# Transformer layer: cross-attention, grouped-query attention over selected cache blocks, gated feed-forward

A Trainium2 kernel in raw Bass, and a series of changes to it. Each change is traced through the code, then its result is given.

The kernel runs one layer in hand-synchronised blocks, among them `cross_attention`, `rotated_keys`, `grouped_attention` and `feed_forward`, each with one instruction stream per engine and named semaphores as the only order between engines. Most large products are formed from a high `F32R` part and a low remainder, the scalar engine or Pool writing the high part and the vector engine the difference. In `cross_attention`, `place_keys` stacks `c_high`, `c_low` and `c_high` again into `c_t` by DMA, and `s_ct` counts those copies. In `grouped_attention`, `head` walks 32 heads in 8 groups of 4: scores, exponentials, Pool scaling, transposed probabilities, then `mix`, which accumulates probabilities times values in `psum[:, 6, :]`. Slot `ST` of `probs_t[0]` holds the 64 new keys, with the high part in rows 0 to 63 and the low part in rows 64 to 127.

## The inputs

The reference program's inputs, by name, type and shape:

~~~text
x: float32 [8, 64, 512]
ctx_4096: float32 [8, 1601, 512]
L0_xattn_Wq_d: float32 [512, 64]
L0_xattn_W_qk: float32 [64, 512]
L0_xattn_Wkv_d: float32 [512, 32]
L0_xattn_Wv_u: float32 [32, 512]
L0_attn_freqs_cos: float32 [1, 64]
L0_attn_freqs_sin: float32 [1, 64]
L0_attn_wq: float32 [4096, 512]
L0_attn_wk: float32 [1024, 512]
L0_attn_wv: float32 [1024, 512]
L0_attn_wo: float32 [512, 4096]
L0_attn_k_cache: float32 [128, 32, 8, 128]
L0_attn_v_cache: float32 [128, 32, 8, 128]
L0_attn_block_idx: int32 [16]
L0_ffn_w1: float32 [1792, 512]
L0_ffn_mean_w1: float32 [1792, 512]
L0_ffn_w2: float32 [512, 1792]
L0_ffn_mean_w2: float32 [512, 1792]
L0_ffn_w3: float32 [1792, 512]
L0_ffn_mean_w3: float32 [1792, 512]
~~~

## The kernel

This version passes the check below. Parts that the changes do not touch are left out, as marked.

~~~python
from contextlib import ExitStack
import concourse.bass as bass
from concourse import mybir
F32 = mybir.dt.float32
F32R = mybir.dt.float32r
I32 = mybir.dt.int32
ALU = mybir.AluOpType
ACT = mybir.ActivationFunctionType
AX = mybir.AxisListType
P = 128
BANK = 512
BATCH, SEQ, DIM = 8, 64, 512
TOK = BATCH * SEQ
TT = TOK // P
DC = DIM // P
EPS = 1e-5
XH, LQ, LKV, XHD = 16, 64, 32, 32
NCTX = 1601
FULL = NCTX // P
TAIL = NCTX - FULL * P
KT = FULL + 1
XQ = XH * SEQ
QTILES = XQ // P
GROUPS = P // LKV
PER_GROUP = FULL // GROUPS
MAIN = PER_GROUP * P
SHIFT = 3 * LKV
STACK = SHIFT + 1
OW = XHD + 1
XSCALE = float(LKV) ** -0.5
NH, NKV, HD = 32, 8, 128
REP = NH // NKV
BLOCK, NBLK, TOPK = 32, 128, 16
NSEL = TOPK * BLOCK
ST = NSEL // P
KEYS = NSEL + SEQ
HALF = KEYS // 2
GSCALE = float(HD) ** -0.5
INTER = 1792
CH = INTER // P
SLOTS = 3
PASSES = ((0, 0), (0, 1), (1, 0))
WSIZE = INTER * DIM
PIECE = WSIZE // P // BATCH
def wait(eng, sem, count):
    if isinstance(count, int) and count <= 0:
        return
    eng.wait_ge(sem, count)
def stand_alone(eng, core):
    eng.wait_ge(core.first_stage, 1)
class Core:
    def __init__(self, nc, ctx, arg, out):
        self.nc, self.ctx, self.arg, self.out = nc, ctx, arg, out
        self.psum = ctx.enter_context(nc.psum_tensor("psum", [P, 8, BANK], F32))
# ... lines 55 to 58 left out
        self.abs_sum = self.sb("abs_sum", [P, BATCH, 3])
        self.cache = self.sb("cache", [P, 2, ST, NKV * HD])
        self.cache_in = self.sem("cache_in")
        self.ctx_in = [self.sem(f"ctx_in{i}") for i in range(2)]
        self.first_stage = self.sem("first_stage_reached")
    def sb(self, name, shape, dt=F32, ctx=None):
        return (ctx or self.ctx).enter_context(self.nc.sbuf_tensor(name, shape, dt))
    def sem(self, name, ctx=None):
        return (ctx or self.ctx).enter_context(self.nc.semaphore(name))
# ... lines 68 to 84 left out
    def turned(self, j):
        return self.core.psum[:, self.first_bank + j, :].rearrange("p (c t) -> p c t", c=DC)
# ... lines 87 to 100 left out
    def root(self, act):
        act.wait_ge(self.s_var, 1)
        act.activation(self.rstd[:, :], self.rstd[:, :], ACT.Sqrt).then_inc(self.s_root, 1)
# ... lines 104 to 166 left out
            def _(pe):
                pe.wait_ge(s_mask, 3)
                norm.turn(pe)
# ... lines 170 to 215 left out
def load_context(core, ctx_t, sp, b, par):
    ctx = core.arg["ctx"]
    sp.dma_start(ctx_t[par][:, :, :],
                 ctx[bass.ds(b, 1)].rearrange("a p c n -> p (a c) n")).then_inc(core.ctx_in[par], 16)
# ... lines 220 to 230 left out
def load_kv_weights(core, kv, sp, g):
    for k, name in enumerate(("wk", "wv")):
        sp.dma_start(kv["by_feature"][:, g, k, :], core.arg[name][g]).then_inc(kv["in"][g], 16)
def load_query_weight(core, qo, sp, g, i):
    sp.dma_start(qo["wq"][:, i, :], core.arg["wq"][bass.ds(g * REP + i, 1)].rearrange("a p c -> (a p) c")
                 ).then_inc(qo["wq_in"][i], 16)
def load_output_weight(core, qo, sp, g, i):
    sp.dma_start(qo["wo"][:, i, :], core.arg["wo"][bass.ds(g * REP + i, 1)].rearrange("a p c -> (a p) c")
                 ).then_inc(qo["wo_in"][i], 16)
def load_ffn_weights(core, ffn, sp, c, par):
    raw, done = ffn["raw"][par], ffn["in"][par]
    for k, pair in enumerate((("w1", "mean_w1"), ("w3", "mean_w3"), ("w2", "mean_w2"))):
        for i, name in enumerate(pair):
            sp.dma_start(raw[:, k, i, :], core.arg[name][c * P:(c + 1) * P, :]).then_inc(done, 16)
# ... lines 245 to 255 left out
            @block.tensor
            def _(pe):
                for c in range(DC):
                    mm = pe.matmul(core.psum[0:LQ, 4, :], w["wq_d"][:, c, :], xn_t[:, c, :],
                                   start=(c == 0), stop=(c == DC - 1))
                mm.then_inc(s_cq, 1)
                pe.wait_ge(s_cq_sb, 1)
                for h in range(XH):
                    wait(pe, s_lo, h - 3)
                    wait(pe, s_hi, h - 3)
                    pe.matmul(core.psum[0:2 * LKV, h % 4, :], w["w_qk"][:, h, :, :], cq_t[:, :],
                              start=True, stop=True).then_inc(s_q, 1)
            @block.scalar
            def _(act):
                act.wait_ge(s_cq, 1)
                act.activation(cq_t[:, :], core.psum[0:LQ, 4, :], ACT.Copy).then_inc(s_cq_sb, 1)
                for h in range(XH):
                    act.wait_ge(s_q, h + 1)
                    act.activation(qt[0:2 * LKV, :, h, :],
                                   core.psum[0:2 * LKV, h % 4, :].rearrange("p (b n) -> p b n", b=BATCH),
                                   ACT.Copy).then_inc(s_hi, 1)
            @block.vector
            def _(dve):
                for h in range(XH):
                    dve.wait_ge(s_hi, h + 1)
                    dve.tensor_tensor(qt[2 * LKV:SHIFT, :, h, :],
                                      core.psum[0:LKV, h % 4, :].rearrange("p (b n) -> p b n", b=BATCH),
                                      qt[0:LKV, :, h, :],
                                      ALU.subtract).then_inc(s_lo, 1)
                dve.wait_ge(s_lo, XH)
PIECES = 4
PIECE_KEYS = (402, 400, 400, 400)
PIECE_AT = (0, 402, 802, 1202)
assert sum(PIECE_KEYS) == NCTX + 1
MAXIMA = PIECES * QTILES
UNITS = (KT + 1) // 2
DENS = UNITS // 2
SCORE_BANK = (0, 2)
U_BANK, DEN_BANK = 4, 5
RING = 6
C_COPIES = 3 * (GROUPS + 1)
DEN_AT = {3: 0, 5: 1, 6: 2}
ABS_AT = {3: 0, 4: 1, 5: 2}
def ring_of(lead, prep):
    if lead is None and prep is None:
        kinds = ("",) * UNITS
    elif lead is None:
        kinds = ("c", "n") + ("",) * (UNITS - 2)
    elif prep is None:
        kinds = ("mmmm", "mmmmm", "mmmmmm", "mmmmmm", "mmmmmm", "mmmmm", "")
    elif lead == 0:
        kinds = ("mmmmmm", "mmmmmm", "mmmmc", "mmmmn", "mmmmmm", "mmmmmm", "")
    else:
        kinds = ("cmmmm", "nmmmmm", "mmmmmm", "mmmmmm", "mmmmmm", "mmmmm", "")
    ring, n, i = [], 0, 0
    for unit in kinds:
        row = []
        for kind in unit:
            row.append((n, kind, i if kind == "m" else prep))
            n, i = n + 1, i + (kind == "m")
        ring.append(row)
    return ring
STEPS = [(s if s >= 0 else None, s + 1 if 0 <= s + 1 < BATCH else None, s + 2 if s + 2 < BATCH else None)
         for s in range(-2, BATCH)]
def rows_of(t):
    return P if t < FULL else TAIL
def tiles_of(u):
    return range(2 * u, min(2 * u + 2, KT))
def cross_attention(core, w, own):
    nc, arg, psum = core.nc, core.arg, core.psum
    ctx_t = w["ctx_t"]
    index = core.sb("index", [1, TOPK], I32, ctx=own)
    c_parts = core.sb("c_parts", [P, MAIN + TAIL], ctx=own)
    c_high = core.sb("c_high", [P, MAIN + TAIL], F32R, ctx=own)
    c_low = core.sb("c_low", [P, MAIN + TAIL], F32R, ctx=own)
    max_part = core.sb("max_part", [P, QTILES, PIECES], ctx=own)
    probs = [core.sb(f"probs{i}", [P, XQ], ctx=own) for i in range(4)]
    sums = [core.sb(f"prob_sums{i}", [P, XQ], ctx=own) for i in range(4)]
    u_all = core.sb("u_all", [P, 2, BANK], ctx=own)
    rden = core.sb("rden", [P, XH // 2], ctx=own)
    mixed = core.sb("mixed", [P, XH, XHD], ctx=own)
# ... lines 337 to 368 left out
    def prob_buffer(b, t):
        return probs[(KT * b + t) % 4]
    def units_done(b, t):
        g = KT * b + t - 4
        return (g // KT) * UNITS + (g % KT) // 2 + 1 if g >= 0 else 0
    def pairs_summed(b, t):
        g = KT * b + t - 4
        return (g // KT) * (UNITS - 1) + min((g % KT) // 2 + 1, UNITS - 1) if g >= 0 else 0
    with nc.Block() as block:
        @block.sync
        def _(sp):
            def load_pieces(b):
                wait(sp, s_abs, 3 * b)
                for k, pair in enumerate(wnames):
                    for i, n in enumerate(pair):
                        sp.dma_start(w_raw[:, k, i, :], flat[n][:, b * PIECE:(b + 1) * PIECE]).then_inc(s_raw, 16)
            def place_keys(b):
# ... lines 386 to 388 left out
                for row, part in ((0, c_high), (LKV, c_low), (2 * LKV, c_high)):
                    for g in range(GROUPS):
                        sp.dma_start(c_t[row:row + LKV, b % 3, g * MAIN:(g + 1) * MAIN].bitcast(F32),
                                     part[g * LKV:(g + 1) * LKV, 0:MAIN].bitcast(F32)).then_inc(s_ct, 16)
# ... lines 393 to 409 left out
            def difference(b, k):
                pool.wait_ge(s_raw, 96 * (b + 1))
                pool.tensor_tensor(w_raw[:, k, 0, :], w_raw[:, k, 0, :], w_raw[:, k, 1, :],
                                   ALU.subtract).then_inc(s_diff, 1)
            def add_pair(b, u):
                pool.wait_ge(s_exp, KT * b + 2 * u + 2)
                wait(pool, s_den, DENS * b + 1 if u >= 4 else DENS * b)
                pool.tensor_tensor(sums[u % 4][:, :], prob_buffer(b, 2 * u)[:, :], prob_buffer(b, 2 * u + 1)[:, :],
                                   ALU.add).then_inc(s_add, 1)
# ... lines 419 to 425 left out
        def _(pe):
# ... lines 427 to 433 left out
            def compress(b, bank):
                pe.wait_ge(s_ctx[b % 2], 16 * (b // 2 + 1))
                for c in range(DC):
                    for g in range(GROUPS):
                        pe.matmul(psum[g * LKV:(g + 1) * LKV, bank, 0:MAIN], w["wkv_d"][:, c, :],
                                  ctx_t[b % 2][:, c, g * MAIN:(g + 1) * MAIN], start=(c == 0), stop=(c == DC - 1))
# ... lines 440 to 443 left out
            def natural(b, bank):
                pe.wait_ge(s_cp, b + 1)
                for i in range(PER_GROUP):
                    pe.transpose(psum[:, bank, i * P:(i + 1) * P], c_parts[:, i * P:(i + 1) * P], core.ident[:, :])
                pe.transpose(psum[0:TAIL, bank, MAIN:MAIN + LKV], c_parts[0:LKV, MAIN:MAIN + TAIL],
                             core.ident[0:LKV, 0:LKV]).then_inc(s_nat, 1)
            def max_scores(b, i, bank):
                piece, qt = divmod(i, QTILES)
                if i == 0:
                    pe.wait_ge(s_ct, 16 * C_COPIES * (b + 1))
                width = PIECE_KEYS[piece]
                pe.matmul(psum[:, bank, 0:width],
# ... lines 456 to 458 left out
            def turn_max(b):
                pe.wait_ge(s_neg, b + 1)
                for qt in range(QTILES):
                    mm = pe.transpose(psum[0:STACK, RING + qt // 4, (qt % 4) * P:(qt % 4 + 1) * P], max_row[:, qt, :],
                                      core.ident[:, :])
                mm.then_inc(s_mt, 1)
# ... lines 465 to 474 left out
            def values(b, u):
                tiles = tiles_of(u)
                pe.wait_ge(s_exp, KT * b + tiles[-1] + 1)
                if u == 0:
                    pe.wait_ge(s_cnat, b + 1)
                    wait(pe, s_mix, b)
                for half in range(2):
                    cols = slice(half * BANK, (half + 1) * BANK)
                    for odd, t in enumerate(tiles):
                        at = 2 * LKV * half + LKV * odd
                        mm = pe.matmul(psum[at:at + LKV, U_BANK, :], c_nat[0:rows_of(t), b % 3, t, :],
                                       prob_buffer(b, t)[0:rows_of(t), cols],
                                       start=(u == 0), stop=(t + 2 >= KT))
                    if len(tiles) == 1:
                        t, at = tiles[0], 2 * LKV * half + LKV
                        mm = pe.matmul(psum[at:at + LKV, DEN_BANK, :], ones[0:rows_of(t), :],
                                       prob_buffer(b, t)[0:rows_of(t), cols], start=False, stop=False)
                mm.then_inc(s_pv, 1)
            def denominators(b, k):
# ... lines 494 to 503 left out
            def mix(b):
                pe.wait_ge(s_u, 2 * (b + 1))
                pe.wait_ge(s_d, 2 * (b + 1))
                for j in range(XH // 2):
                    for half in range(2):
                        mm = pe.matmul(psum[half * SEQ:(half + 1) * SEQ, U_BANK, j * OW:(j + 1) * OW],
                                       u_all[:, half, j * SEQ:(j + 1) * SEQ], wv_u[:, half * (XH // 2) + j, :],
                                       start=True, stop=True)
                mm.then_inc(s_o, 1)
# ... lines 513 to 558 left out
        def _(act):
# ... lines 560 to 567 left out
            def compressed(b, bank):
# ... lines 569 to 574 left out
                act.wait_ge(s_cp, b + 1)
                wait(act, s_ct, 16 * C_COPIES * b)
                act.activation(c_high[:, 0:MAIN], c_parts[:, 0:MAIN], ACT.Copy)
                act.activation(c_high[0:LKV, MAIN:MAIN + TAIL], c_parts[0:LKV, MAIN:MAIN + TAIL],
                               ACT.Copy).then_inc(s_chi, 1)
            def shift_row(b):
                act.wait_ge(s_mt, b + 1)
                act.activation(q_t[SHIFT:STACK, b, :, :].rearrange("p (a h) n -> p a (h n)", a=2),
                               psum[SHIFT:STACK, RING:RING + 2, :], ACT.Copy).then_inc(s_shift, 1)
            def copy_den(b):
                act.wait_ge(s_den, DENS * (b + 1))
                wait(act, s_o, b)
                for half in range(2):
                    act.activation(u_all[2 * LKV:P, half, :], psum[half * 2 * LKV:(half + 1) * 2 * LKV, DEN_BANK, :],
                                   ACT.Copy).then_inc(s_d, 1)
# ... lines 590 to 601 left out
        def _(dve):
# ... lines 603 to 610 left out
            def negate_max(b):
                dve.wait_ge(s_max, MAXIMA * (b + 1))
                wait(dve, s_mt, b)
                dve.tensor_reduce(max_row[:, :, SHIFT], max_part[:, :, :], AX.X, ALU.max,
                                  negate=True).then_inc(s_neg, 1)
            def compressed_low(b):
                dve.wait_ge(s_chi, b + 1)
                wait(dve, s_ct, 16 * C_COPIES * b)
                dve.tensor_tensor(c_low[:, 0:MAIN], c_parts[:, 0:MAIN], c_high[:, 0:MAIN], ALU.subtract)
                dve.tensor_tensor(c_low[0:LKV, MAIN:MAIN + TAIL], c_parts[0:LKV, MAIN:MAIN + TAIL],
                                  c_high[0:LKV, MAIN:MAIN + TAIL], ALU.subtract).then_inc(s_clo, 1)
            def place_values(b, bank):
                dve.wait_ge(s_nat, b + 1)
                wait(dve, s_pv, UNITS * (b - 2))
                dve.tensor_copy(c_nat[:, b % 3, 0:FULL, :].rearrange("p (g i) l -> p i g l", g=GROUPS),
                                psum[:, bank, 0:MAIN].rearrange("p (i g l) -> p i g l", i=PER_GROUP, g=GROUPS))
                dve.tensor_copy(c_nat[0:TAIL, b % 3, FULL, :],
                                psum[0:TAIL, bank, MAIN:MAIN + LKV]).then_inc(s_cnat, 1)
            def abs_sum(b, k):
                dve.wait_ge(s_diff, 3 * b + k + 1)
                dve.tensor_reduce(core.abs_sum[:, b:b + 1, k], w_raw[:, k, 0, :], AX.X, ALU.add,
                                  apply_absolute_value=True).then_inc(s_abs, 1)
# ... lines 633 to 638 left out
            def update_x(b):
                rows = slice((b % 2) * SEQ, (b % 2 + 1) * SEQ)
                out = psum[:, U_BANK, 0:XH // 2 * OW].rearrange("p (h w) -> p h w", h=XH // 2)
                dve.wait_ge(s_o, b + 1)
                dve.reciprocal(rden[:, :], out[:, :, XHD]).then_inc(s_rd, 1)
                dve.wait_ge(s_rd, b + 1)
                for half in range(2):
                    at = slice(half * SEQ, (half + 1) * SEQ)
                    mm = dve.tensor_tensor(mixed[rows, half * (XH // 2):(half + 1) * (XH // 2), :],
                                           out[at, :, 0:XHD],
                                           rden[at, :].unsqueeze(2).to_broadcast([SEQ, XH // 2, XHD]), ALU.mult)
                mm.then_inc(s_mix, 1)
                dve.wait_ge(s_mix, b + 1)
# ... lines 652 to 680 left out
def rotated_keys(core, own, norm, kv, qo, xe, k_high, k_low, v_new):
# ... lines 682 to 692 left out
    def new_key_bank(g):
        return g % 2
    def new_value_bank(g):
        return 3 + g % 2
    def selected_bank(g):
        return (7, 2)[g % 2]
    def selected_keys(g):
        return slice(g * KEYS, g * KEYS + NSEL)
    def new_keys(g):
        return slice(g * KEYS + NSEL, (g + 1) * KEYS)
    with nc.Block() as block:
        @block.sync
        def _(sp):
            for g in range(NKV):
                load_kv_weights(core, kv, sp, g)
            for i in range(REP):
                load_query_weight(core, qo, sp, 0, i)
                load_output_weight(core, qo, sp, 0, i)
        @block.tensor
        def _(pe):
            def rotate_back(g):
                wait(pe, s_lo, g - 1)
                pe.matmul(psum[:, selected_bank(g), :].rearrange("p (n k) -> p n k", n=TOPK), core.rope[:, :],
                          selected[:, :, g, :], start=True, stop=True).then_inc(s_back, 1)
            def new_token(g):
                pe.wait_ge(s_w[g], 32)
                wait(pe, s_nlo, g - 1)
                for c in range(DC):
                    mm = pe.matmul(psum[:, new_key_bank(g), 0:SEQ], kv_t[:, g, 0, c * P:(c + 1) * P], xe[:, c, :],
                                   start=(c == 0), stop=(c == DC - 1))
                mm.then_inc(s_new, 1)
# ... lines 724 to 726 left out
                for c in range(DC):
                    mm = pe.matmul(psum[0:SEQ, new_value_bank(g), 0:P], xe[:, c, :], kv_t[:, g, 1, c * P:(c + 1) * P],
                                   start=(c == 0), stop=(c == DC - 1))
                mm.then_inc(s_vnew, 1)
# ... lines 731 to 740 left out
        def _(act):
            def high(g):
                act.wait_ge(s_back, g + 1)
                act.activation(k_high[:, selected_keys(g)], psum[:, selected_bank(g), :], ACT.Copy,
                               scale=GSCALE).then_inc(s_hi, 1)
# ... lines 746 to 749 left out
            for g in range(NKV):
                act.wait_ge(s_new, g + 1)
                act.activation(k_high[:, new_keys(g)], psum[:, new_key_bank(g), 0:SEQ], ACT.Copy,
                               scale=core.turn_square[:, 0:1]).then_inc(s_nhi, 1)
                act.wait_ge(s_vnew, g + 1)
                for rows in (slice(0, SEQ), slice(SEQ, 2 * SEQ)):
                    copied = act.activation(v_new[rows, g, :], psum[0:SEQ, new_value_bank(g), 0:P], ACT.Copy)
                copied.then_inc(s_vsb, 1)
                if g + 2 < NKV:
                    high(g + 2)
        @block.vector
        def _(dve):
            def low(g):
                dve.wait_ge(s_hi, g + 1)
                dve.scalar_tensor_tensor(out=k_low[:, selected_keys(g)], in0=psum[:, selected_bank(g), :], scalar=GSCALE,
                                         in1=k_high[:, selected_keys(g)], op0=ALU.mult,
                                         op1=ALU.subtract).then_inc(s_lo, 1)
            norm.normalise(dve)
            for g in range(2):
                low(g)
            norm.low_parts(dve)
            for g in range(NKV):
                dve.wait_ge(s_nhi, g + 1)
                dve.scalar_tensor_tensor(out=k_low[:, new_keys(g)], in0=psum[:, new_key_bank(g), 0:SEQ],
                                         scalar=core.turn_square[:, 0:1], in1=k_high[:, new_keys(g)], op0=ALU.mult,
                                         op1=ALU.subtract).then_inc(s_nlo, 1)
                if g + 2 < NKV:
                    low(g + 2)
            dve.wait_ge(s_lo, NKV)
            dve.wait_ge(s_nlo, NKV)
QUERY_PARTS = ((range(0, 3), range(3, 4), range(4, 5), range(5, 3 * DC)),
               (range(0, 2), range(2, 3), range(3, 4), range(4, 3 * DC)))
def turn_bank(qt):
    return 4 + qt % 2
def grouped_attention(core, own, qo, ffn, xh, xl, k_high, k_low, v_sel, v_new):
    nc, arg, psum = core.nc, core.arg, core.psum
    wq_nat, wo_nat, wq_in, wo_in = qo["wq"], qo["wo"], qo["wq_in"], qo["wo_in"]
    wq_t = [core.sb(f"wq_t_{s}", [P, DC, HD], F32R, ctx=own) for s in ("high", "low")]
    wo_t = [core.sb(f"wo_t_{s}", [P, REP, DIM], F32R, ctx=own) for s in ("high", "low")]
    q_t = [core.sb(f"query_t_{s}", [P, TOK], F32R, ctx=own) for s in ("high", "low")]
    value = [core.sb(f"value_{s}", [P, ST + 1, HD], F32R, ctx=own) for s in ("high", "low")]
    probs = core.sb("head_probs", [P, TT, KEYS], ctx=own)
    probs_t = [core.sb("probs_t_high", [P, ST + 1, TOK], F32R, ctx=own),
               core.sb("probs_t_low", [P, ST, TOK], F32R, ctx=own)]
    mixed_t = [core.sb(f"mixed_t_{s}", [P, REP, TOK], F32R, ctx=own) for s in ("high", "low")]
    neg_max = core.sb("neg_max", [P, TT], ctx=own)
    den = core.sb("den", [P, TT], ctx=own)
    rden = core.sb("inverse_den", [P, TT], ctx=own)
    names = {
        "wqh": "query_weight_high_done", "wql": "query_weight_low_done", "woh": "output_weight_high_done",
        "wol": "output_weight_low_done", "xo": "output_tile_added", "q": "queries_done", "qh": "queries_high_done", "ql": "queries_low_done",
        "s": "head_scores_done", "max": "head_max_done", "exp": "head_probs_done", "rd": "head_den_inverted",
        "norm": "head_probs_scaled", "pt": "head_probs_turned", "th": "turned_high_done", "tl": "turned_low_done",
        "tailh": "tail_high_done", "taill": "tail_low_done", "vz": "value_low_rest_zeroed", "vh": "value_high_done", "vl": "value_low_done", "pv": "head_mix_done",
        "ah": "mix_high_done", "al": "mix_low_done", "o": "output_tile_done",
    }
    s = {k: core.sem(v, own) for k, v in names.items()}
    def has_weight(g, i):
        return not isinstance(g, int) or REP * g + i < NH - 2
    def run(eng, head):
        for i in range(REP):
            head(0, i, True, i > 0, True)
        with eng.Fori(1, NKV - 1) as g:
            for i in range(REP):
                head(g, i, True, True, True)
        for i in range(REP):
            head(NKV - 1, i, True, True, i < REP - 1)
        head(NKV, 0, False, True, False)
    with nc.Block() as block:
        @block.sync
        def _(sp):
            load_ffn_weights(core, ffn, sp, 0, 0)
            with sp.Fori(1, NKV) as g:
                for i in range(REP):
                    wait(sp, s["wql"], REP * (g - 1) + i + 1)
                    load_query_weight(core, qo, sp, g, i)
                    stand_alone(sp, core)
                    wait(sp, s["wol"], REP * (g - 1) + i + 1)
                    load_output_weight(core, qo, sp, g, i)
        @block.tensor
        def _(pe):
            def queries(products):
                for k in products:
                    (a, b), c = PASSES[k // DC], k % DC
                    mm = pe.matmul(psum[:, 7, :], wq_t[a][:, c, :], (xh, xl)[b][:, c, :],
                                   start=(k == 0), stop=(k == 3 * DC - 1))
                if products[-1] == 3 * DC - 1:
                    mm.then_inc(s["q"], 1)
            def score(g, n, qt):
                wait(pe, s["exp"], TT * n + qt - 1)
                if qt == 0:
                    pe.wait_ge(s["ql"], n + 1)
                for half in range(2):
                    bank = 2 * (qt % 2) + half
                    keys = bass.ds(g * KEYS + half * HALF, HALF)
                    for step, (a, b) in enumerate(PASSES):
                        mm = pe.matmul(psum[:, bank, 0:HALF], q_t[a][:, qt * P:(qt + 1) * P],
                                       (k_high, k_low)[b][:, keys], start=(step == 0), stop=(step == 2))
                mm.then_inc(s["s"], 1)
            def turn_probs(g, i, qt):
                last = REP * g + i - 1
                bank = psum[:, turn_bank(qt), :]
                pe.wait_ge(s["norm"], TT * last + qt + 1)
                wait(pe, s["tl"], TT * last + qt - 1)
                if i == 1 and qt < 2:
                    wait(pe, s["xo"], TT * (g - 1) + qt + 3)
                if qt == 0:
                    wait(pe, s["al"], last)
                for t in range(ST):
                    pe.transpose(bank[:, t * P:(t + 1) * P], probs[:, qt, t * P:(t + 1) * P], core.ident[:, :])
                pe.transpose(psum[0:SEQ, 6, qt * P:(qt + 1) * P], probs[:, qt, NSEL:KEYS],
                             core.ident[:, :]).then_inc(s["pt"], 1)
            def mix(last):
                pe.wait_ge(s["taill"], last + 1)
                pe.wait_ge(s["th"], TT * (last + 1))
                for t in range(ST):
                    pe.matmul(psum[:, 6, :], value[0][:, t, :], probs_t[0][:, t, :], start=(t == 0), stop=False)
                pe.matmul(psum[:, 6, :], value[0][:, ST, :], probs_t[0][:, ST, :], start=False, stop=False)
                pe.wait_ge(s["vl"], 2 * ((last // REP) + 1) if isinstance(last, int) else vl_at[0])
                pe.matmul(psum[:, 6, :], value[1][:, ST, :], probs_t[0][:, ST, :], start=False, stop=False)
                for t in range(ST):
                    pe.matmul(psum[:, 6, :], value[1][:, t, :], probs_t[0][:, t, :], start=False, stop=False)
                pe.wait_ge(s["tl"], TT * (last + 1))
                for t in range(ST):
                    mm = pe.matmul(psum[:, 6, :], value[0][:, t, :], probs_t[1][:, t, :],
                                   start=False, stop=(t == ST - 1))
                mm.then_inc(s["pv"], 1)
            def output(g, qt):
                bank = psum[:, turn_bank(qt), :]
                if qt == 0:
                    pe.wait_ge(s["wol"], REP * g)
                if qt >= 2:
                    pe.wait_ge(s["xo"], TT * (g - 1) + qt - 1)
                for i in range(REP):
                    if i == REP - 1:
                        wait(pe, s["al"], REP * g)
                    for step, (a, b) in enumerate(PASSES):
                        mm = pe.matmul(bank, mixed_t[a][:, i, qt * P:(qt + 1) * P], wo_t[b][:, i, :],
                                       start=(i == 0 and step == 0), stop=(i == REP - 1 and step == 2))
                mm.then_inc(s["o"], 1)
            vl_at = [None]
            def head(g, i, this, last, nxt):
                n = REP * g + i
                vl_at[0] = 2 * g + (2 if i else 0)
                for qt in range(TT):
                    if this:
                        score(g, n, qt)
                    if nxt and qt < TT - 1:
                        if qt == 0:
                            pe.wait_ge(s["wql"], n + 2)
                        queries(QUERY_PARTS[i == 0][qt])
                    if last:
                        turn_probs(g, i, qt)
                if nxt:
                    queries(QUERY_PARTS[i == 0][TT - 1])
                if last:
                    mix(n - 1)
                if i == 0 and last:
                    for qt in range(TT):
                        output(g, qt)
            pe.wait_ge(s["vz"], 1)
            pe.wait_ge(s["wql"], 1)
            queries(range(3 * DC))
            run(pe, head)
        @block.scalar
        def _(act):
            flat_high = wq_t[0][:, :, :].rearrange("p c d -> p (c d)")
            def query_weight_high(g, i):
                act.wait_ge(wq_in[i], 16 * (g + 1))
                act.activation(flat_high, wq_nat[:, i, :], ACT.Copy).then_inc(s["wqh"], 1)
            def queries_high(n):
                act.wait_ge(s["q"], n + 1)
                act.activation(q_t[0][:, :], psum[:, 7, :], ACT.Copy).then_inc(s["qh"], 1)
            def head(g, i, this, last, nxt):
                n = REP * g + i
                for qt in range(TT - 1):
                    if this:
                        exponential(n, qt)
                    if last:
                        turned_high(g, i, qt)
                if last:
                    act.wait_ge(s["pt"], TT * n)
                    act.activation(probs_t[0][0:SEQ, ST, :], psum[0:SEQ, 6, :], ACT.Copy).then_inc(s["tailh"], 1)
                    turned_high(g, i, TT - 1)
                if this:
                    exponential(n, TT - 1)
                if nxt:
                    queries_high(n + 1)
                if nxt and has_weight(g, i):
                    query_weight_high(g + (i + 2) // REP, (i + 2) % REP)
                if this and i > 0:
                    output_weight_high(g, i)
                if last:
                    act.wait_ge(s["pv"], n)
                    act.activation(mixed_t[0][:, (i - 1) % REP, :], psum[:, 6, :], ACT.Copy).then_inc(s["ah"], 1)
                if this and i == 0:
                    output_weight_high(g, i)
            def exponential(n, qt):
                act.wait_ge(s["max"], TT * n + qt + 1)
                wait(act, s["pt"], TT * (n - 1) + qt + 1)
                act.activation(probs[:, qt, :].rearrange("p (a k) -> p a k", a=2),
                               psum[:, 2 * (qt % 2):2 * (qt % 2) + 2, 0:HALF],
                               ACT.Exp, bias=neg_max[:, qt:qt + 1], accum_out=den[:, qt:qt + 1]).then_inc(s["exp"], 1)
            def turned_high(g, i, qt):
                act.wait_ge(s["pt"], TT * (REP * g + i - 1) + qt + 1)
                act.activation(probs_t[0][:, 0:ST, qt * P:(qt + 1) * P],
                               psum[:, turn_bank(qt), :].rearrange("p (t q) -> p t q", t=ST),
                               ACT.Copy).then_inc(s["th"], 1)
            def output_weight_high(g, i):
                act.wait_ge(wo_in[i], 16 * (g + 1))
                if i == 0:
                    wait(act, s["o"], TT * g)
                act.activation(wo_t[0][:, i, :], wo_nat[:, i, :], ACT.Copy).then_inc(s["woh"], 1)
# ... lines 963 to 967 left out
        def _(dve):
            def query_weight_low(g, i):
                dve.wait_ge(s["wqh"], REP * g + i + 1)
                dve.tensor_tensor(flat_wq(1), wq_nat[:, i, :], flat_wq(0), ALU.subtract).then_inc(s["wql"], 1)
            def queries_low(n):
                dve.wait_ge(s["qh"], n + 1)
                dve.tensor_tensor(q_t[1][:, :], psum[:, 7, :], q_t[0][:, :], ALU.subtract).then_inc(s["ql"], 1)
            def values_low(g):
                dve.wait_ge(s["vh"], 2 * g + 2)
                dve.tensor_tensor(value[1][:, 0:ST, :], v_sel[:, :, bass.ds(g * HD, HD)], value[0][:, 0:ST, :],
                                  ALU.subtract).then_inc(s["vl"], 1)
                dve.tensor_tensor(value[1][0:SEQ, ST, :], v_new[0:SEQ, bass.ds(g, 1), :].rearrange("p a d -> p (a d)"),
                                  value[0][0:SEQ, ST, :], ALU.subtract).then_inc(s["vl"], 1)
            def flat_wq(a):
                return wq_t[a][:, :, :].rearrange("p c d -> p (c d)")
            def turned_low(g, i, qt):
                dve.wait_ge(s["th"], TT * (REP * g + i - 1) + qt + 1)
                dve.tensor_tensor(probs_t[1][:, 0:ST, qt * P:(qt + 1) * P],
                                  psum[:, turn_bank(qt), :].rearrange("p (t q) -> p t q", t=ST),
                                  probs_t[0][:, 0:ST, qt * P:(qt + 1) * P], ALU.subtract).then_inc(s["tl"], 1)
            def invert(n, qt):
                dve.wait_ge(s["exp"], TT * n + qt + 1)
                wait(dve, s["norm"], TT * (n - 1) + qt + 1)
                dve.reciprocal(rden[:, qt:qt + 1], den[:, qt:qt + 1]).then_inc(s["rd"], 1)
            def output_weight_low(g, i):
                dve.wait_ge(s["woh"], REP * g + i + 1)
                dve.tensor_tensor(wo_t[1][:, i, :], wo_nat[:, i, :], wo_t[0][:, i, :],
                                  ALU.subtract).then_inc(s["wol"], 1)
            def head(g, i, this, last, nxt):
# ... lines 997 to 1008 left out
                if last:
                    dve.wait_ge(s["tailh"], n)
                    dve.tensor_tensor(probs_t[0][SEQ:P, ST, :], psum[0:SEQ, 6, :], probs_t[0][0:SEQ, ST, :],
                                      ALU.subtract).then_inc(s["taill"], 1)
                    turned_low(g, i, TT - 1)
                if this:
                    invert(n, TT - 1)
                if nxt:
                    queries_low(n + 1)
                if nxt and has_weight(g, i):
                    query_weight_low(g + (i + 2) // REP, (i + 2) % REP)
                if this and i > 0:
                    output_weight_low(g, i)
                if last:
                    dve.wait_ge(s["ah"], n)
                    j = (i - 1) % REP
                    dve.tensor_tensor(mixed_t[1][:, j, :], psum[:, 6, :], mixed_t[0][:, j, :],
                                      ALU.subtract).then_inc(s["al"], 1)
                if i == 0 and last:
                    for qt in range(TT):
                        dve.wait_ge(s["o"], TT * (g - 1) + qt + 1)
                        dve.tensor_tensor(core.x[:, qt, :], psum[:, turn_bank(qt), :],
                                          core.x[:, qt, :], ALU.add).then_inc(s["xo"], 1)
                if this and i == 0:
                    output_weight_low(g, i)
                    values_low(g)
            query_weight_low(0, 0)
            queries_low(0)
            query_weight_low(0, 1)
            run(dve, head)
            dve.wait_ge(s["xo"], TT * NKV)
        @block.gpsimd
        def _(pool):
            def values(g):
                pool.tensor_copy(value[0][:, 0:ST, :], v_sel[:, :, bass.ds(g * HD, HD)]).then_inc(s["vh"], 1)
                pool.tensor_copy(value[0][:, ST, :],
                                 v_new[:, bass.ds(g, 1), :].rearrange("p a d -> p (a d)")).then_inc(s["vh"], 1)
            def head(g, i, this, last, nxt):
                n = REP * g + i
                if not this:
                    return
                for qt in range(TT):
                    pool.wait_ge(s["rd"], TT * n + qt + 1)
                    pool.tensor_tensor(probs[:, qt, :], probs[:, qt, :], rden[:, qt:qt + 1].to_broadcast([P, KEYS]),
                                       ALU.mult).then_inc(s["norm"], 1)
                if i == 0:
                    wait(pool, s["pv"], n)
                    values(g)
            pool.memset(value[1][SEQ:P, ST, :].bitcast(F32), 0.0).then_inc(s["vz"], 1)
            pool.wait_ge(s["vz"], 1)
            pool.wait_ge(core.cache_in, 2 * TOPK * 16)
            run(pool, head)
def feed_forward(core, own, norm, ffn, xh, xl):
    nc, arg, psum = core.nc, core.arg, core.psum
    ones = core.sb("ones", [P, P], ctx=own)
    total = core.sb("abs_total", [P, 3], ctx=own)
    coeff = core.sb("coeff", [P, 3], ctx=own)
    raw, s_raw = ffn["raw"], ffn["in"]
    quant = [core.sb(f"ffn_quant{i}", [P, 3, DIM], ctx=own) for i in range(2)]
    w_t = [[core.sb(f"ffn_w_{s}{i}", [P, 3, DIM], F32R, ctx=own) for s in ("high", "low")] for i in range(SLOTS)]
    gate = core.sb("gate", [P, TOK], ctx=own)
    hidden = core.sb("hidden", [P, TOK], ctx=own)
    hid = [[core.sb(f"hidden_{s}{i}", [P, TOK], F32R, ctx=own) for s in ("high", "low")] for i in range(2)]
    s_ones = core.sem("ones_ready", own)
    s_tot = core.sem("abs_summed", own)
    s_all = core.sem("abs_spread", own)
    s_co = core.sem("coeff_ready", own)
    s_diff = core.sem("ffn_diff_done", own)
    s_sign = core.sem("ffn_sign_done", own)
    s_quant = core.sem("ffn_quant_done", own)
    s_wh = core.sem("ffn_high_done", own)
    s_wl = core.sem("ffn_low_done", own)
    s_gu = [core.sem(f"gate_up_done{k}", own) for k in range(2)]
    s_silu = core.sem("silu_done", own)
    s_h = core.sem("hidden_done", own)
    s_hh = core.sem("hidden_high_done", own)
    s_hl = core.sem("hidden_low_done", own)
    s_d = core.sem("down_done", own)
    s_x = core.sem("final_sum_done", own)
    s_out = core.sem("out_written", own)
    def gate_bank(c, k):
        return 4 + 2 * (c % 2) + k
    with nc.Block() as block:
        @block.sync
        def _(sp):
            for c in range(1, CH):
                wait(sp, s_quant, 3 * (c - SLOTS + 1))
                load_ffn_weights(core, ffn, sp, c, c % SLOTS)
            out = core.out.rearrange("b n e -> (b n) e").rearrange("(j p) e -> p j e", p=P)
            for j in range(TT):
# ... lines 1099 to 1143 left out
            def signs(c):
                act.wait_ge(s_diff, c + 1)
                act.activation(quant[c % 2][:, :, :], quant[c % 2][:, :, :], ACT.Sign).then_inc(s_sign, 1)
            def high(c):
                wait(act, s_d, c - SLOTS + 1)
                for k in range(3):
                    act.wait_ge(s_quant, 3 * c + k + 1)
                    act.activation(w_t[c % SLOTS][0][:, k, :], quant[c % 2][:, k, :], ACT.Copy).then_inc(s_wh, 1)
# ... lines 1152 to 1205 left out
def layer(nc, out, **arg):
    with ExitStack() as ctx:
        core = Core(nc, ctx, arg, out)
        with ExitStack() as own:
            even_ctx = core.cache.rearrange("p a t c -> p (a t c)")[:, 0:DC * NCTX].rearrange("p (c n) -> p c n", c=DC)
            w = {
# ... lines 1212 to 1217 left out
                "max_row": core.sb("max_row", [P, QTILES, STACK], ctx=own),
                "q_t": core.sb("q_t", [STACK, BATCH, XH, SEQ], F32R, ctx=own),
            }
            with ExitStack() as first:
# ... lines 1222 to 1232 left out
        with ExitStack() as own:
# ... lines 1234 to 1244 left out
            with ExitStack() as first:
# ... lines 1246 to 1248 left out
                }
                xe = core.sb("new_tokens", [P, DC, SEQ], ctx=first)
                norm = LayerNorm(core, "norm2", first, parts=(xh, xl), exact=xe, exact_tokens=SEQ, first_bank=3)
                rotated_keys(core, first, norm, kv, qo, xe, k_high, k_low, v_new)
            grouped_attention(core, own, qo, ffn, xh, xl, k_high, k_low, v_sel, v_new)
# ... lines 1254 to 1259 left out
INPUTS = {
# ... lines 1261 to 1267 left out
def context_by_feature(a):
    return a.reshape(BATCH, NCTX, DC, P).transpose(0, 3, 2, 1)
def heads_by_feature(a):
    return a.reshape(-1, HD, DC, P).transpose(0, 3, 2, 1).reshape(-1, P, DIM)
def output_by_head(a):
    return a.T.reshape(NH, HD, DIM)
def keys_by_feature(a):
    return a.transpose(0, 3, 2, 1).reshape(NBLK, HD, NKV * BLOCK)
def gates_by_feature(a):
    return a.reshape(CH, P, DC, P).transpose(0, 3, 2, 1).reshape(INTER, DIM)
def down_by_hidden(a):
    return a.T
LAYOUTS = {"ctx": context_by_feature,
# ... lines 1281 to 1284 left out
def kernel(**inputs):
# ... lines 1286 to 1288 left out
    from concourse.bass_utils import run_bass_kernel_spmd as _run
    nc = _bacc.Bacc("TRN2", target_bir_lowering=False, num_devices=1)
    arrays, args = {}, {}
    for short, name in INPUTS.items():
# ... lines 1293 to 1297 left out
        args[short] = nc.dram_tensor(f"in_{name}_dram", a.shape, _mybir.dt.from_np(a.dtype),
                                     kind="ExternalInput").ap()
    out = nc.dram_tensor("out_0_dram", (BATCH, SEQ, DIM), F32, kind="ExternalOutput").ap()
# ... lines 1301 to 1304 left out
~~~

## The check

Each version is built for the chip and then run in the instruction-level simulator with its race detector on. The run must end, and the outputs must be finite and agree with the reference within bounds. A version can fail by a data race (a PSUM bank conflict among them), a semaphore race, a deadlock, NaN or inf, wrong values, a read of memory that it has not written, or a refusal by the build. The simulator fills memory that was never written with NaN and refuses most reads of bytes that still belong to an earlier tile.

## Change 1, to the kernel above

~~~diff
--- before.py
+++ after.py
@@ -907,7 +907,6 @@
                 if i == 0 and last:
                     for qt in range(TT):
                         output(g, qt)
-            pe.wait_ge(s["vz"], 1)
             pe.wait_ge(s["wql"], 1)
             queries(range(3 * DC))
             run(pe, head)
~~~

The change removes the tensor engine's wait on `s["vz"]` at the start of `grouped_attention`, leaving the Pool memset and the Pool's own wait in place. Two things are to be checked: whether the chain through `s["vh"]` and `s["vl"]` orders the memset before `mix` reads `value[1][SEQ:P, ST, :]`, and whether the `s["vl"]` count awaited in `mix` requires `values_low` for that group.

Pool issues the memset with `.then_inc(s["vz"], 1)`, then `pool.wait_ge(s["vz"], 1)`, and only afterwards `run(pool, head)`. The Trainium skill's GPSIMD page says consecutive Pool instructions are no barrier between its cores but a wait on the completion semaphore is, so the memset has ended before `values(0)` begins. `values(0)` raises `s["vh"]` twice; `values_low(0)` waits for 2 of them and raises `s["vl"]` twice; `mix` waits on `s["vl"]` before `value[1][:, ST, :]`. The zeros precede the read through this chain. `values_low` writes only rows `0:SEQ` of that slot, so one ordering serves every group.

The first call, `head(0, 0, True, False, True)`, has `last` false and no `mix`. The next has `last` = 0 and waits for `2 * ((last // REP) + 1)`, 2, which needs both subtractions of group 0. Later counts are 2g at i = 0, 2g + 2 otherwise, and 16 for `last` = 31. The opening `queries(range(3 * DC))` reads `wq_t`, `xh` and `xl`, with `s["wql"]` still awaited.

Verdict: it passes the check.

Result: the version passed the check.

## Change 2, to the kernel above

~~~diff
--- before.py
+++ after.py
@@ -866,7 +866,7 @@
                     pe.matmul(psum[:, 6, :], value[0][:, t, :], probs_t[0][:, t, :], start=(t == 0), stop=False)
                 pe.matmul(psum[:, 6, :], value[0][:, ST, :], probs_t[0][:, ST, :], start=False, stop=False)
                 pe.wait_ge(s["vl"], 2 * ((last // REP) + 1) if isinstance(last, int) else vl_at[0])
-                pe.matmul(psum[:, 6, :], value[1][:, ST, :], probs_t[0][:, ST, :], start=False, stop=False)
+                pe.matmul(psum[:, 6, :], value[1][0:SEQ, ST, :], probs_t[0][0:SEQ, ST, :], start=False, stop=False)
                 for t in range(ST):
                     pe.matmul(psum[:, 6, :], value[1][:, t, :], probs_t[0][:, t, :], start=False, stop=False)
                 pe.wait_ge(s["tl"], TT * (last + 1))
~~~

The change restricts the matmul of `value[1][:, ST, :]` with `probs_t[0][:, ST, :]` in `mix` to partitions `0:SEQ` and keeps the memset and its waits. Two things are to be checked: whether partitions `SEQ:P` contribute exactly zero to that product, and whether the shorter contraction still accumulates into all of `psum[:, 6, :]` within the open group.

The Pool memset puts 0.0 in `value[1][SEQ:P, ST, :]` before `run(pool, head)`, and the tensor engine waits for `s["vz"]` first. In slot `ST`, `values_low` writes `value[1][0:SEQ, ST, :]` for each group, so rows 64 to 127 keep their zeros. Their partners in `probs_t[0][SEQ:P, ST, :]` are finite differences, turned probabilities minus their high part. Zero times a finite number is zero, so those 64 terms of each sum add nothing. The low part still enters through the full matmul with `value[0][:, ST, :]`.

The operands are now 64 by 128 and 64 by 512. A matmul computes `lhsT.T @ rhs`, so the output remains 128 partitions by 512 columns, all of `psum[:, 6, :]`; the contraction length changes only the number of terms. The group has 4 + 1 + 1 + 4 + 4 = 14 matmuls. The first has `start` true over the same area, and the changed sixth has `start=False`. By the Trainium skill's PSUM page, a matmul without the first flag adds where the written bits are set, so the open sum continues.

Verdict: it passes the check.

Result: the version passed the check.

## Change 3, to the kernel above

~~~diff
--- before.py
+++ after.py
@@ -293,7 +293,7 @@
 SCORE_BANK = (0, 2)
 U_BANK, DEN_BANK = 4, 5
 RING = 6
-C_COPIES = 3 * (GROUPS + 1)
+C_COPIES = 6
 DEN_AT = {3: 0, 5: 1, 6: 2}
 ABS_AT = {3: 0, 4: 1, 5: 2}
 def ring_of(lead, prep):
~~~

The change sets `C_COPIES`, the number of `s_ct` copies counted per batch entry, to 6 in place of `3 * (GROUPS + 1)`. Two things are to be checked: whether the `s_ct` wait in `max_scores` is met only after every `place_keys` copy into `c_t` has landed, and whether the `s_ct` waits before rewriting `c_high` and `c_low` cover every copy still reading them.

`GROUPS` is 128 // 32 = 4, so the printed loop in `place_keys` issues 3 x 4 = 12 copies into `c_t`, each with `.then_inc(s_ct, 16)`: 192 for one batch entry from these alone. With `C_COPIES` = 6, `max_scores` waits at b = 0 for 16 x 6 x 1 = 96. The Trainium skill's DMA page says the engines of a copy post their increments independently and copies need not complete in issue order. The 96 can come from the first six copies, or partly from later ones while an early one is in flight. The tensor engine's wait on `s_ct` has no fixed set of copies behind it, a semaphore race, and on a chip the scores could use parts of `c_t` not yet landed.

The waits before rewriting `c_high` and `c_low` are a second fault. At b = 0 their count is 0 and `wait` returns; at b = 1 it is 96, while copies may still read both buffers. The wait in `max_scores` is met first: for `lead == 0`, `ring_of` lists sixteen `m` entries before the `c` of batch 1.

Verdict: it fails with a semaphore race.

Result: the version failed with a semaphore race.

~~~text
SemaphoreRace: PE (I-992) waits for semaphore $134 c_stack_placed >= 96, which can be met by SP (I-330) (incremented it to 16), SP (I-331) (incremented it to 32), SP (I-332) (incremented it to 48), SP (I-333) (incremented it to 64), SP (I-334) (incremented it to 80), SP (I-335) (incremented it to 96) and also by SP (I-332) (incremented it to 48), SP (I-333) (incremented it to 64), SP (I-334) (incremented it to 80), SP (I-335) (incremented it to 96), SP (I-336) (incremented it to 112), SP (I-337) (incremented it to 128): on hardware the wait may pass after either.
~~~
